# A change to a kernel

A Trainium2 kernel in raw Bass. Each change is traced through the code before it is run; then its result is given, and at the end why.

## The inputs

From the reference program:

~~~python
kernel_name = 'mk_adaln_ffn_d2_seqx_r8_3db213'
~~~

The reference program's inputs, by name, type and shape:

~~~text
x: float32 [128, 32, 256]
itok_B_0_7: int32 [128]
fside_8xS_0: float32 [8, 32]
itok_B_0_6: int32 [128]
L0_cond_weights: float32 [8, 32, 32]
L0_ffn_gate_w: float32 [8, 256]
L0_ffn_w1: float32 [8, 176, 256]
L0_ffn_w2: float32 [8, 256, 176]
L0_ffn_w3: float32 [8, 176, 256]
L0_ffn_sw1: float32 [352, 256]
L0_ffn_sw2: float32 [256, 352]
L0_ffn_sw3: float32 [352, 256]
L1_cond_W: float32 [256, 256]
L1_cond_A: float32 [8, 16, 256]
L1_cond_Bm: float32 [8, 256, 16]
L1_cond_scalings: float32 [8]
L1_ffn_w_gating: float32 [2, 256, 1024]
L1_ffn_w_linear: float32 [1024, 256]
~~~

## The kernel

This version passes the check below. Parts that the changes do not touch are left out, as marked.

~~~python
from contextlib import ExitStack
import numpy as np
import concourse.bass as bass
from concourse import mybir
F32 = mybir.dt.float32
F32R = mybir.dt.float32r
BF16 = mybir.dt.bfloat16
F8 = mybir.dt.float8e4
I32 = mybir.dt.int32
ALU = mybir.AluOpType
ACT = mybir.ActivationFunctionType
AX = mybir.AxisListType
P = 128
BATCH, CH, D = 128, 32, 256
TOK = BATCH * CH
TILES = TOK // P
GT = 4
GTOK = GT * P
GROUPS = TILES // GT
BPT = P // CH
E, INNER = 8, 176
SHARED = 2 * INNER
HALF = INNER // 2
SC = 118
SCH = [(0, SC), (SC, SC), (2 * SC, SHARED - 2 * SC)]
KC = D // P
HID = 1024
HC = HID // P
SLOT_TILES = 2 * TILES + E
PAIRS = SLOT_TILES // 2
WORDS = SLOT_TILES // 8
SHIFT = 15
W_STEPS = PAIRS // 2 - 2
TAIL = 2 * TILES
TROW = 34
C_ID, C_LOW, C_BLK, C_CH, C_N16, C_PART, C_DESC, C_EXCL, C_J = 0, 128, 256, 260, 261, 262, 264, 272, 336
C_PACK = C_J + SLOT_TILES
C_DUMP = C_PACK + SLOT_TILES
C_COLS = C_DUMP + E
FP8_MAX = 240.0
COND = ((0, 1), (2, 3))
def adaln_ffn(nc, subjects, adapters, consts, table, x, gate, sw13, sw2, rw13, rw2, l1w, scal, wgate, wlin, out, slots_in, slots_out):
# ... lines 43 to 48 left out
    with ctx:
        base = [(nc.sbuf_base + 63) // 64 * 64]
        def at(name, shape, dt, place=None):
            place = base if place is None else place
            size = int(np.prod(shape[1:])) * mybir.dt.size(dt)
            t = nc.alloc_sbuf_tensor_at(name, shape, dt, offset=place[0])
            place[0] += (size + 63) // 64 * 64
            return t
        def sem(name):
            return ctx.enter_context(nc.semaphore(name))
        def psum(name, shape, dt=F32):
            return ctx.enter_context(nc.psum_tensor(name, shape, dt))
        cst = at("cst", [P, C_COLS], F32)
        onesc = at("onesc", [P, 32], BF16)
        spare = at("spare", [P, 4], F32)
        zero = at("zero", [P, D], F32)
        xres = at("xres", [P, TILES, D], F32)
        prob = at("prob", [P, 2, TILES], F32)
# ... lines 67 to 124 left out
        def hidden(name, place):
            return (at("sil" + name, [SC, 2, GTOK], F32, place), at("hsf" + name, [SC, 2, GTOK], F32, place),
                    at("hsh" + name, [SC, 3, GTOK], F32R, place), at("hsl" + name, [SC, 3, GTOK], F32R, place))
# ... lines 128 to 156 left out
        d1 = at("d1", [P, E], F32, pq)
        d2 = at("d2", [P, E], F32, pq)
        d3 = at("d3", [P, E], F32, pq)
        padi = at("padi", [P, E], I32, pq)
        te1 = at("te1", [1, SLOT_TILES, E], F32, te_at)
        te2 = at("te2", [1, SLOT_TILES], F32, te_at)
        te3 = at("te3", [1, SLOT_TILES], F32, te_at)
        low5 = at("low5", [1, WORDS], F32, te_at)
        high3 = at("high3", [1, WORDS], F32, te_at)
        next2 = at("next2", [1, WORDS], F32, te_at)
        lowi = at("lowi", [1, WORDS], I32, te_at)
        highi = at("highi", [1, WORDS], I32, te_at)
        highs = at("highs", [1, WORDS], I32, te_at)
        assert pq[0] <= pa[0], (pq[0], pa[0])
        q = [after_routed - 8 * (KC * SHARED * E + 2 * D * E)]
        ga = at("ga", [P, 2, GT, D], F32, q)
        gb = at("gb", [P, 2, GT, D], F32, q)
        xm = at("xm", [P, 2, GT, D], F32, q)
        xmh = at("xmh", [P, KC, GTOK], F32R, q)
        xml = at("xml", [P, KC, GTOK], F32R, q)
        xaf = at("xaf", [P, GTOK], F32, q)
        xah = at("xah", [P, GTOK], F32R, q)
        xal = at("xal", [P, GTOK], F32R, q)
        h8 = at("h8", [P, 2, KC, GTOK], F8, q)
        gel = at("gel", [P, 2, GTOK], BF16, q)
        ff1 = at("ff1", [P, 2, GTOK], BF16, q)
        actb = at("actb", [P, 4, GTOK], BF16, q)
        act8 = at("act8", [P, HC, GTOK], F8, q)
        ob = at("ob", [P, GT, D], BF16, q)
        fin = at("fin", [P, 2, GT, D], F32, q)
        assert q[0] <= after_routed
        bank = [psum(f"bank{i}", [P, 512]) for i in range(8)]
        S = {}
        def s(name):
            if name not in S:
                S[name] = sem(name)
            return S[name]
        for name in ("ids_in subj_in const_in gate_in sw_in rows_ready zeroed c_link c_prep rowi_ready bd_ready "
                     "cond_done xt_ready T_done xtT_ready logit_psum logit_kept "
                     "m_sub m_exp r_ob r_rank r_link r_slots r_pads r_expert sw_hi sw_split scattered "
                     "xs_in xs_T xs_hi xs_split g_done u_done sil_ready h_ready hh_ready hs_split z_done z_added "
                     "rw_in rw_hi rw_split "
                     "xr_T xr_hi xr_split up_done silr_ready hr_ready hr_T hr_hi hr_split y_done y_kept "
                     "l1_in l1_hi l1_ready y_stored "
                     "comb_a comb_done xm_T xm_hi xm_split xa_done xa_m xa_hi xa_split H_done h8_ready "
                     "gate_done up2_done gel_ready ff1_ready act_ready act8_ready down_done ob_ready fin_ready last0 last1").split():
            s(name)
        x_in = [sem(f"x_in{g}") for g in range(GROUPS)]
        w_in = [sem(f"w_in{g}") for g in range(GROUPS)]
        xt_kept = [sem(f"xt_kept{k}") for k in range(2)]
        xg_in = [sem(f"xg_in{k}") for k in range(2)]
        y_out = [sem(f"y_out{k}") for k in range(2)]
        first_in = [sem(f"first_in{j}") for j in range(GT)]
        yg_in = [sem(f"yg_in{k}") for k in range(2)]
        o_out = [sem(f"o_out{k}") for k in range(2)]
        ident = cst[:, C_ID:C_ID + P]
        block = ctx.enter_context(nc.Block())
        @block.sync
        def _(sp):
            sp.dma_start(subj[:, :], subjects).then_inc(s("subj_in"), 16)
            sp.dma_start(cst[:, :], consts).then_inc(s("const_in"), 16)
            for g in range(GROUPS):
                if g in (1, 3, 5):
                    sp.wait_ge(w_in[g // 2], 16 * GT)
                sp.dma_start(xres[:, g * GT:(g + 1) * GT, :], x_t[g]).then_inc(x_in[g], 16)
                if g == 0:
                    sp.dma_start(gatew[:, :, :], gate).then_inc(s("gate_in"), 16)
                    sp.dma_start(scl[:, :], scal).then_inc(s("gate_in"), 16)
                    sp.dma_start(idi[:, :], adapters.partition_broadcast(P)).then_inc(s("ids_in"), 16)
            def keep_xt(i, k):
                sp.wait_ge(s("xt_ready"), i * GT + GT)
                sp.dma_start(xt[:, bass.ds(i * GT, GT), :], xtr[:, k]).then_inc(xt_kept[k], 16)
            with sp.Fori(0, GROUPS // 2 - 1) as half:
                for k in range(2):
                    keep_xt(half * 2 + k, k)
            sp.wait_ge(xt_kept[0], 16 * (GROUPS // 2 - 1))
            sp.dma_start(xs[:, :, :], xt[:, 0:GT, :]).then_inc(s("xs_in"), 16)
            for k in range(2):
                keep_xt(GROUPS - 2 + k, k)
            for k in range(2):
                sp.wait_ge(xt_kept[k], 16 * GROUPS // 2)
            sp.dma_start(w13raw[:, :, :].rearrange("p a f -> p (a f)"), rw13.rearrange("p a f -> p (a f)")).then_inc(s("rw_in"), 16)
            sp.dma_start(w2raw[:, :, :].rearrange("p a f -> p (a f)"), rw2.rearrange("p a f -> p (a f)")).then_inc(s("rw_in"), 16)
            with sp.Fori(1, GROUPS) as i:
                sp.wait_ge(s("xs_T"), i)
                sp.dma_start(xs[:, :, :], xt[:, bass.ds(i * GT, GT), :]).then_inc(s("xs_in"), 16)
            sp.wait_ge(s("scattered"), 16 * (2 * TILES + E))
            sp.wait_ge(s("xs_in"), 16 * GROUPS)
            sp.dma_start(xg[:, 0], sin_t[0]).then_inc(xg_in[0], 16)
            sp.dma_start(xg[:, 1], sin_t[1]).then_inc(xg_in[1], 16)
            sp.dma_start(l1st[:, :, :], l1w).then_inc(s("l1_in"), 16)
            for k in range(2):
                sp.wait_ge(s("xr_T"), k + 1)
                sp.dma_start(xg[:, k], sin_t[k + 2]).then_inc(xg_in[k], 16)
            with sp.Fori(1, PAIRS // 2 - 1) as half:
                i = half * 2
                for k in range(2):
                    sp.wait_ge(s("xr_T"), i + k + 1)
                    sp.dma_start(xg[:, k], sin_t[bass.ds(i + k + 2, 1)].rearrange("a p j f -> p (a j) f")).then_inc(xg_in[k], 16)
                    sp.wait_ge(s("y_kept"), i + k - 1)
                    sp.dma_start(sout_t[bass.ds(i + k - 2, 1)].rearrange("a p j f -> p (a j) f"), yr[:, k].rearrange("p (j f) -> p j f", j=2)).then_inc(y_out[k], 16)
                for st, src, cols in ((wgst, wgate, KC * 2 * HID // W_STEPS), (wlst, wlin, HC * D // W_STEPS)):
                    sp.dma_start(st[:, bass.ds(half * cols - cols, cols)], src[:, bass.ds(half * cols - cols, cols)]
                                 ).then_inc(s("l1_in"), 16)
            for i in range(PAIRS - 4, PAIRS):
                sp.wait_ge(s("y_kept"), i + 1)
                sp.dma_start(sout_t[i], yr[:, i % 2].rearrange("p (j f) -> p j f", j=2)).then_inc(y_out[i % 2], 16)
            for k in range(2):
                sp.wait_ge(y_out[k], 16 * PAIRS // 2)
            sp.sem_inc(s("y_stored"), 1)
            with sp.Fori(0, GROUPS // 2 - 1) as half:
                i = half * 2
                for k in range(2):
                    sp.wait_ge(s("fin_ready"), (i + k) * 2 + 2)
                    sp.dma_start(out_t[bass.ds(i + k, 1)].rearrange("a p j f -> p (a j) f"), fin[:, k]).then_inc(o_out[k], 16)
            sp.wait_ge(s("fin_ready"), 2 * GROUPS - 2)
            sp.dma_start(out_t[GROUPS - 2], fin[:, 0]).then_inc(o_out[0], 16)
            for h, ready in ((0, "last0"), (1, "last1")):
                sp.wait_ge(s(ready), 1)
                sp.dma_start(out_t[GROUPS - 1][:, 2 * h:2 * h + 2, :], fin[:, 1, 2 * h:2 * h + 2, :]).then_inc(o_out[1], 16)
            sp.wait_ge(o_out[0], 16 * GROUPS // 2)
            sp.wait_ge(o_out[1], 16 * GROUPS // 2 + 16)
        @block.gpsimd
        def _(pool):
            pool.memset(onesc[:, :], 1.0).then_inc(s("c_prep"), 1)
            pool.memset(onesb[:, :], 1.0).then_inc(s("c_prep"), 1)
            pool.memset(zero[:, :], 0.0).then_inc(s("c_prep"), 1)
            pool.wait_ge(s("rowi_ready"), 1)
            for g in range(GROUPS):
                for t in range(g * GT, (g + 1) * GT):
                    pool.indirect_dma_start(out=wrow[:, t, :], out_offset=None, in_=table,
                                            in_offset=bass.IndirectOffsetOnAxis(rowi[:, t:t + 1], 0)).then_inc(w_in[g], 16)
                if g >= 1:
                    pool.wait_ge(w_in[g - 1], 16 * GT)
                    pool.wait_ge(x_in[g - 1], 16)
                    pool.sem_inc(s("rows_ready"), 1)
            pool.wait_ge(w_in[GROUPS - 1], 16 * GT)
            pool.wait_ge(x_in[GROUPS - 1], 16)
            pool.sem_inc(s("rows_ready"), 1)
            pool.wait_ge(s("c_prep"), 3)
            pool.dma_start(tail, zero[:, :].unsqueeze(1).broadcast_to([P, SLOT_TILES - TAIL, D])).then_inc(s("zeroed"), 16)
            pool.wait_ge(s("r_slots"), 1)
            pool.wait_ge(s("zeroed"), 16)
            for k in range(2):
                pool.wait_ge(xt_kept[k], 16 * GROUPS // 2)
            for t in range(TILES):
                for k in range(2):
                    pool.indirect_dma_start(out=slots_in, out_offset=bass.IndirectOffsetOnAxis(slot[:, k, t:t + 1], 0),
                                            in_=xt[:, t, :], in_offset=None).then_inc(s("scattered"), 16)
            pool.wait_ge(s("r_pads"), 1)
            for e in range(E):
                pool.indirect_dma_start(out=slots_in, out_offset=bass.IndirectOffsetOnAxis(padi[:, e:e + 1], 0),
                                        in_=zero[:, :], in_offset=None).then_inc(s("scattered"), 16)
            pool.wait_ge(s("y_stored"), 1)
            def gather(g):
                if g >= 2:
                    pool.wait_ge(s("comb_done"), (g - 1) * GT)
                for j in range(GT):
                    for k, buf in enumerate((ga, gb)):
                        pool.indirect_dma_start(out=buf[:, g % 2, j, :], out_offset=None, in_=slots_out,
                                                in_offset=bass.IndirectOffsetOnAxis(slot[:, k, g * GT + j:g * GT + j + 1], 0)
                                                ).then_inc(yg_in[g % 2] if g else first_in[j], 16)
            def final(g):
                for h in range(2):
                    pool.wait_ge(s("ob_ready"), g * 2 + h + 1)
                    if h == 0 and g >= 2:
                        pool.wait_ge(o_out[g % 2], 16 * (g // 2))
                    pool.tensor_tensor(fin[:, g % 2, 2 * h:2 * h + 2, :].rearrange("p a b -> p (a b)"),
                                       xm[:, g % 2, 2 * h:2 * h + 2, :].rearrange("p a b -> p (a b)"),
                                       ob[:, 2 * h:2 * h + 2, :].rearrange("p a b -> p (a b)"), ALU.add
                                       ).then_inc(s("fin_ready"), 1)
            gather(0)
            gather(1)
            for g in range(GROUPS):
                if g >= 1:
                    final(g - 1)
                if g + 2 < GROUPS:
                    gather(g + 2)
        @block.scalar
        def _(act):
            act.wait_ge(w_in[1], 16 * GT)
            act.dma_start(swst[:, :], sw13).then_inc(s("sw_in"), 16)
            act.dma_start(sw2st[:, :], sw2).then_inc(s("sw_in"), 16)
            def conditioned(i, k):
                if not isinstance(i, int) or i >= 2:
                    act.wait_ge(xt_kept[k], i * 8 - 8 * k)
                    act.wait_ge(s("T_done"), i * 2 - 2)
                for j in range(GT):
                    act.wait_ge(s("cond_done"), i * GT + j // 2 * 2 + 2)
                    act.activation(xtr[:, k, j, :], bank[COND[k][j // 2]][:, (j % 2) * D:(j % 2 + 1) * D], ACT.Identity,
                                   bias=wrow[:, bass.ds(i * GT + j, 1), CH:CH + 1].rearrange("p a b -> p (a b)")
                                   ).then_inc(s("xt_ready"), 1)
# ... lines 349 to 351 left out
            act.activation(sw13h[:, :, :].rearrange("p a b -> p (a b)"), swst[:, :], ACT.Copy)
            act.activation(sw2h[:, :, :].rearrange("p a b -> p (a b)"), sw2st[:, :], ACT.Copy).then_inc(s("sw_hi"), 1)
            with act.Fori(1, GROUPS // 2) as half:
                for k in range(2):
                    conditioned(half * 2 + k, k)
            def shared_x_hi(i, first=False):
                act.wait_ge(s("xs_T"), i + 1)
                if not first:
                    act.wait_ge(s("u_done"), i * 3)
                for c in range(KC):
                    act.activation(xsh[:, c, :], bank[4 + c][:, :], ACT.Copy).then_inc(s("xs_hi"), 1)
            def shared_act(i, buffers=hidden_s, first=False):
                sil, hsf, hsh, _ = buffers
                for c, (_, rows) in enumerate(SCH):
                    b = c % 2
                    act.wait_ge(s("g_done"), i * 3 + c + 1)
                    if c >= 2:
                        act.wait_ge(s("h_ready"), i * 3 + c - 1)
                    act.activation(sil[0:rows, b, :], bank[b][0:rows, :], ACT.Silu).then_inc(s("sil_ready"), 1)
                    act.wait_ge(s("h_ready"), i * 3 + c + 1)
                    if c == 0 and not first:
                        act.wait_ge(s("z_done"), i * 2)
                    act.activation(hsh[0:rows, c, :], hsf[0:rows, b, :], ACT.Copy).then_inc(s("hh_ready"), 1)
            def routed_weight_hi(i):
                act.wait_ge(s("rw_in"), 32)
                act.activation(w13h[:, bass.ds(i, 1), :].rearrange("p a f -> p (a f)"),
                               w13raw[:, bass.ds(i, 1), :].rearrange("p a f -> p (a f)"), ACT.Copy)
                act.activation(w2h[:, bass.ds(i, 1), :].rearrange("p a f -> p (a f)"),
                               w2raw[:, bass.ds(i, 1), :].rearrange("p a f -> p (a f)"), ACT.Copy
                               ).then_inc(s("rw_hi"), 1)
            shared_x_hi(0, True)
            act.wait_ge(s("m_sub"), 1)
            act.activation(r2[:, :, :], r1[:, :, :], ACT.Exp).then_inc(s("m_exp"), 1)
            for k in range(2):
                act.wait_ge(xt_kept[k], 16 * GROUPS // 2)
            shared_act(0, first=True)
            shared_x_hi(1)
            routed_weight_hi(0)
            with act.Fori(1, GROUPS - 1) as i:
                shared_act(i)
                shared_x_hi(i + 1)
                routed_weight_hi(i)
            routed_weight_hi(GROUPS - 1)
            def routed_x_hi(i, k):
                act.wait_ge(s("xr_T"), i + 1)
                act.activation(xgh[:, k, :], bank[2 + k][:, :], ACT.Copy).then_inc(s("xr_hi"), 1)
            def routed_silu(i):
                for j in range(2):
                    act.wait_ge(s("up_done"), 2 * i + j + 1)
                    act.activation(silr[:, j, :], bank[j][:, 0:INNER], ACT.Silu).then_inc(s("silr_ready"), 1)
            def routed_h_hi(i):
                act.wait_ge(s("hr_T"), i + 1)
                act.activation(hrh[:, :], bank[4][0:HALF, :], ACT.Copy).then_inc(s("hr_hi"), 1)
            def routed_y(i, k, first=False):
                act.wait_ge(s("y_done"), i + 1)
                if not first:
                    act.wait_ge(y_out[k], i * 8 - 8 * k)
                act.activation(yr[:, k, :], bank[5 + k][:, :], ACT.Copy).then_inc(s("y_kept"), 1)
            act.wait_ge(s("scattered"), 16 * (2 * TILES + E))
            routed_x_hi(0, 0)
            routed_x_hi(1, 1)
            routed_silu(0)
            def routed(i, k, first=False):
                routed_h_hi(i - 1)
                routed_x_hi(i + 1, k)
                routed_silu(i)
                routed_y(i - 1, k, first)
            routed(1, 0, True)
            routed(2, 1, True)
            with act.Fori(1, PAIRS // 2 - 1) as half:
                for k in range(2):
                    routed(half * 2 + 1 + k, k)
            routed_h_hi(PAIRS - 2)
            routed_silu(PAIRS - 1)
            routed_y(PAIRS - 2, 0)
            routed_h_hi(PAIRS - 1)
            routed_y(PAIRS - 1, 1)
            act.wait_ge(s("l1_in"), 16 + 32 * W_STEPS)
            act.activation(l1h[:, :, :].rearrange("p a b -> p (a b)"), l1st[:, :, :].rearrange("p a b -> p (a b)"),
                           ACT.Copy).then_inc(s("l1_hi"), 1)
            act.wait_ge(s("y_stored"), 1)
            shared_act(GROUPS - 1, hidden_late)
            def x_hi(g, first=False):
                act.wait_ge(s("xm_T"), g + 1)
                if not first:
                    act.wait_ge(s("H_done"), g * 2)
                for c in range(KC):
                    act.activation(xmh[:, c, :], bank[4 + c][:, :], ACT.Copy).then_inc(s("xm_hi"), 1)
            def xa_hi(g):
                act.wait_ge(s("xa_m"), g + 1)
                act.activation(xah[:, :], xaf[:, :], ACT.Copy).then_inc(s("xa_hi"), 1)
            def gelu(g, c, first=False):
                b = c % 2
                act.wait_ge(s("gate_done"), g * HC + c + 1)
                if not first or c >= 2:
                    act.wait_ge(s("act_ready"), g * HC + c - 1)
                act.activation(gel[:, b, :], bank[b][:, :], ACT.Gelu_apprx_tanh).then_inc(s("gel_ready"), 1)
                act.wait_ge(s("up2_done"), g * HC + c + 1)
                act.activation(ff1[:, b, :], bank[2 + b][:, :], ACT.Copy).then_inc(s("ff1_ready"), 1)
            def down_out(g, h, first=False):
                act.wait_ge(s("down_done"), g * 2 + h + 1)
                if not first:
                    act.wait_ge(s("fin_ready"), g * 2 - 1 + h)
                act.activation(ob[:, 2 * h:2 * h + 2, :].rearrange("p a b -> p (a b)"), bank[6 + h][:, :],
                               ACT.Copy).then_inc(s("ob_ready"), 1)
            def ffn(g, first=False, last=False):
                for c in range(HC):
                    gelu(g, c, first)
                    if c == 5 and not last:
                        x_hi(g + 1)
                if not last:
                    xa_hi(g + 1)
                down_out(g, 0, first)
                down_out(g, 1, first)
            x_hi(0, True)
            xa_hi(0)
            ffn(0, first=True)
            with act.Fori(1, GROUPS - 1) as g:
                ffn(g)
            ffn(GROUPS - 1, last=True)
        @block.vector
        def _(dve):
            def stand(g, col):
                if not isinstance(g, int):
                    dve.tensor_copy(spare[:, col:col + 1], cst[:, 0:1])
            links = [0]
            def link(ins):
                links[0] += 1
                ins.then_inc(s("c_link"), 1)
                dve.wait_ge(s("c_link"), links[0])
# ... lines 482 to 486 left out
            def block_diagonal(i):
                if isinstance(i, int):
                    dve.wait_ge(w_in[i], 16 * GT)
                    dve.wait_ge(x_in[i], 16)
                else:
                    dve.wait_ge(s("rows_ready"), i + 1)
                if not isinstance(i, int) or i >= 1:
                    dve.wait_ge(s("cond_done"), i * GT)
                dve.tensor_tensor(
                    bd[:, :, :, :], wrow[:, bass.ds(i * GT, GT), 0:CH].unsqueeze(2).broadcast_to([P, GT, BPT, CH]),
                    cst[:, C_BLK:C_BLK + BPT].unsqueeze(1).unsqueeze(3).broadcast_to([P, GT, BPT, CH]), ALU.mult
                    ).then_inc(s("bd_ready"), 1)
            def keep_xT(i, first=False):
                if not first:
                    dve.wait_ge(s("logit_psum"), i)
                for h in range(2):
                    dve.wait_ge(s("T_done"), i * 2 + h + 1)
                    dve.tensor_copy(xtT[:, 2 * h:2 * h + 2].rearrange("p a b c -> p (a b c)"),
                                    bank[6 + h][:, :]).then_inc(s("xtT_ready"), 1)
            def keep_logits(i, bk=5):
                dve.wait_ge(s("logit_psum"), i + 1)
                dve.tensor_copy(logit[:, bass.ds(i * GT, GT), :].rearrange("p a b -> p (a b)"),
                                bank[bk][:, 0:GT * E]).then_inc(s("logit_kept"), 1)
            def keep_xT_logits(i, bk=5):
                keep_xT(i)
                keep_logits(i - 1, bk)
# ... lines 513 to 519 left out
            dve.wait_ge(s("sw_in"), 32)
            dve.wait_ge(s("sw_hi"), 1)
            dve.tensor_tensor(sw13l[:, :, :].rearrange("p a b -> p (a b)"), swst[:, :],
                              sw13h[:, :, :].bitcast(F32).rearrange("p a b -> p (a b)"), ALU.subtract)
            dve.tensor_tensor(sw2l[:, :, :].rearrange("p a b -> p (a b)"), sw2st[:, :],
                              sw2h[:, :, :].bitcast(F32).rearrange("p a b -> p (a b)"), ALU.subtract).then_inc(s("sw_split"), 1)
            with dve.Fori(1, GROUPS - 2) as i:
                block_diagonal(i + 2)
                keep_xT_logits(i)
            for i in range(GROUPS - 2, GROUPS):
                keep_xT_logits(i, 1)
            def shared_x_lo(i):
                for c in range(KC):
                    dve.wait_ge(s("xs_hi"), i * KC + c + 1)
                    dve.tensor_tensor(xsl[:, c, :], bank[4 + c][:, :], xsh[:, c, :].bitcast(F32),
                                      ALU.subtract).then_inc(s("xs_split"), 1)
            def shared_mul(i, chunks=range(3), buffers=hidden_s):
                sil, hsf, hsh, hsl = buffers
                for c in chunks:
                    rows, b = SCH[c][1], c % 2
                    dve.wait_ge(s("sil_ready"), i * 3 + c + 1)
                    dve.wait_ge(s("u_done"), i * 3 + c + 1)
                    dve.tensor_tensor(hsf[0:rows, b, :], sil[0:rows, b, :], bank[2 + b][0:rows, :],
                                      ALU.mult).then_inc(s("h_ready"), 1)
                    dve.wait_ge(s("hh_ready"), i * 3 + c + 1)
                    dve.tensor_tensor(hsl[0:rows, c, :], hsf[0:rows, b, :], hsh[0:rows, c, :].bitcast(F32),
                                      ALU.subtract).then_inc(s("hs_split"), 1)
            def add_shared(i):
                for h in range(2):
                    dve.wait_ge(s("z_done"), i * 2 + h + 1)
                    rows = xres[:, bass.ds(i * GT + 2 * h, 2), :].rearrange("p a b -> p (a b)")
                    dve.tensor_tensor(rows, rows, bank[6 + h][:, :], ALU.add).then_inc(s("z_added"), 1)
            def routed_weight_lo(i):
                dve.wait_ge(s("rw_hi"), i + 1)
                for raw, hi, lo in ((w13raw, w13h, w13l), (w2raw, w2h, w2l)):
                    ins = dve.tensor_tensor(lo[:, bass.ds(i, 1), :].rearrange("p a f -> p (a f)"),
                                            raw[:, bass.ds(i, 1), :].rearrange("p a f -> p (a f)"),
                                            hi[:, bass.ds(i, 1), :].bitcast(F32).rearrange("p a f -> p (a f)"), ALU.subtract)
                ins.then_inc(s("rw_split"), 1)
            def over_e(v):
                return v.unsqueeze(2).broadcast_to([P, TILES, E])
# ... lines 561 to 564 left out
            link(dve.tensor_reduce(s1[:, :], logit[:, :, :], AX.X, ALU.max))
            dve.tensor_tensor(r1[:, :, :], logit[:, :, :], over_e(s1[:, :]), ALU.subtract).then_inc(s("m_sub"), 1)
            dve.wait_ge(s("m_exp"), 1)
            link(dve.tensor_reduce(s2[:, :], r2[:, :, :], AX.X, ALU.add))
            link(dve.reciprocal(s1[:, :], s2[:, :]))
            link(dve.tensor_tensor(r3[:, :, :], r2[:, :, :], over_e(s1[:, :]), ALU.mult))
            def pick(scores, hot, top, tmp, near):
                link(dve.tensor_reduce(top, scores, AX.X, ALU.max))
                link(dve.tensor_tensor(tmp, scores, over_e(top), ALU.is_equal))
                link(dve.tensor_tensor(tmp, tmp, desc, ALU.mult))
                link(dve.tensor_reduce(near, tmp, AX.X, ALU.max))
                link(dve.tensor_tensor(hot, tmp, over_e(near), ALU.is_equal))
# ... lines 577 to 581 left out
            link(dve.tensor_tensor(ohb[:, :, :], oh1[:, :, :], oh2[:, :, :], ALU.add))
            with nc.allow_low_precision("counts up to 32 are exact in bfloat16"):
                dve.tensor_reduce(cntb[:, :], ohb[:, :, :].rearrange("p t e -> p e t"), AX.X, ALU.add).then_inc(s("r_ob"), 1)
            shared_mul(0, [2])
            shared_x_lo(1)
            dve.wait_ge(s("r_rank"), 1)
            link(dve.tensor_scalar(n1[:, :], bank[3][:, TILES * E:TILES * E + E], float(P - 1), None, ALU.add))
            link(dve.tensor_scalar(n2[:, :], n1[:, :], 7, None, ALU.arith_shift_right))
            link(dve.tensor_copy(nt[:, :], n2[:, :]))
            link(dve.tensor_tensor(nn[:, :, :], nt[:, :].unsqueeze(1).broadcast_to([P, E, E]),
# ... lines 592 to 600 left out
            link(dve.tensor_copy(slot[:, :, :], s3[:, :, :]))
            dve.sem_inc(s("r_slots"), 1)
            routed_weight_lo(0)
            add_shared(0)
# ... lines 605 to 610 left out
            link(dve.tensor_tensor(padi[:, :], d2[:, :], dump, ALU.add))
            dve.sem_inc(s("r_pads"), 1)
            link(dve.tensor_tensor(te1[:, :, :], cst[0:1, C_J:C_J + SLOT_TILES].unsqueeze(2).broadcast_to([1, SLOT_TILES, E]),
                                   end[0:1, :].unsqueeze(1).broadcast_to([1, SLOT_TILES, E]), ALU.is_ge))
            link(dve.tensor_reduce(te2[:, :], te1[:, :, :], AX.X, ALU.add))
            link(dve.tensor_scalar(te3[:, :], te2[:, :], float(E - 1), None, ALU.min))
            link(dve.tensor_tensor(te2[:, :], te3[:, :], cst[0:1, C_PACK:C_PACK + SLOT_TILES], ALU.mult))
            by_word = te2[:, :].rearrange("p (q m) -> p q m", m=8)
# ... lines 619 to 623 left out
            link(dve.scalar_tensor_tensor(highi[:, 0:WORDS - 1], next2[:, 1:WORDS], float(E ** 3), high3[:, 0:WORDS - 1],
                                          ALU.mult, ALU.add))
            link(dve.tensor_scalar(highs[:, :], highi[:, :], SHIFT, None, ALU.logical_shift_left))
            link(dve.tensor_tensor(tword[:, :], highs[:, :], lowi[:, :], ALU.bitwise_or))
            dve.sem_inc(s("r_expert"), 1)
            with dve.Fori(1, GROUPS - 1) as i:
                shared_mul(i)
                shared_x_lo(i + 1)
# ... lines 632 to 634 left out
            def routed_x_lo(i, k):
                dve.wait_ge(s("xr_hi"), i + 1)
                dve.tensor_tensor(xgl[:, k, :], bank[2 + k][:, :], xgh[:, k, :].bitcast(F32),
                                  ALU.subtract).then_inc(s("xr_split"), 1)
            def routed_mul(i):
                for j in range(2):
                    dve.wait_ge(s("silr_ready"), 2 * i + j + 1)
                    dve.tensor_tensor(hr[:, j, :], silr[:, j, :], bank[j][:, INNER:2 * INNER],
                                      ALU.mult).then_inc(s("hr_ready"), 1)
            def routed_h_lo(i):
                dve.wait_ge(s("hr_hi"), i + 1)
                dve.tensor_tensor(hrl[:, :], bank[4][0:HALF, :], hrh[:, :].bitcast(F32),
                                  ALU.subtract).then_inc(s("hr_split"), 1)
            routed_x_lo(0, 0)
            routed_x_lo(1, 1)
            routed_mul(0)
            with dve.Fori(0, PAIRS // 2 - 1) as half:
                for k in range(2):
                    i = half * 2 + 1 + k
# ... lines 654 to 667 left out
            def combine_a(g, k, j):
                dve.scalar_tensor_tensor(ga[:, k, j, :], ga[:, k, j, :], prob[:, 0, bass.ds(g * GT + j, 1)],
                                         xres[:, bass.ds(g * GT + j, 1), :].rearrange("p a b -> p (a b)"),
                                         ALU.mult, ALU.add).then_inc(s("comb_a"), 1)
            def combine_b(g, k, j):
                dve.wait_ge(s("comb_a"), g * GT + j + 1)
                dve.scalar_tensor_tensor(xm[:, k, j, :], gb[:, k, j, :], prob[:, 1, bass.ds(g * GT + j, 1)],
                                         ga[:, k, j, :], ALU.mult, ALU.add).then_inc(s("comb_done"), 1)
            def gathered(g, k):
                dve.wait_ge(yg_in[k], g * 64 + 64 * k)
            def x_lo(g):
                for c in range(KC):
                    dve.wait_ge(s("xm_hi"), g * KC + c + 1)
                    dve.tensor_tensor(xml[:, c, :], bank[4 + c][:, :], xmh[:, c, :].bitcast(F32),
                                      ALU.subtract).then_inc(s("xm_split"), 1)
            def xa_mask(g):
                nb = GT * BPT
                dve.wait_ge(s("xa_done"), g + 1)
                dve.tensor_tensor(xaf[:, :].rearrange("p (b c) -> p b c", b=nb), bank[4][:, :].rearrange("p (b c) -> p b c", b=nb),
                                  amask[:, bass.ds(g * nb, nb)].unsqueeze(2).broadcast_to([P, nb, CH]),
                                  ALU.mult).then_inc(s("xa_m"), 1)
            def xa_lo(g):
                dve.wait_ge(s("xa_hi"), g + 1)
                dve.tensor_tensor(xal[:, :], xaf[:, :], xah[:, :].bitcast(F32), ALU.subtract).then_inc(s("xa_split"), 1)
            def to_h8(g, k):
                for c in range(KC):
                    dve.wait_ge(s("H_done"), g * KC + c + 1)
                    stand(g, 1 + c)
                    dve.tensor_scalar(h8[:, k, c, :], bank[5 - c][:, :], FP8_MAX, -FP8_MAX, ALU.min, ALU.max,
                                      saturate=False).then_inc(s("h8_ready"), 1)
            def gated(g, c, first):
                b = c % 2
                dve.wait_ge(s("ff1_ready"), g * HC + c + 1)
                if c == 1 and not first:
                    dve.wait_ge(s("down_done"), g * 2)
                if c >= 4 or not first:
# ... lines 704 to 713 left out
            def to_act8(c):
                dve.tensor_scalar(act8[:, c, :], actb[:, c % 4, :], FP8_MAX, -FP8_MAX, ALU.min, ALU.max,
                                  saturate=False).then_inc(s("act8_ready"), 1)
# ... lines 717 to 749 left out
            ffn(0, 0, True, False)
            with dve.Fori(0, GROUPS // 2 - 1) as half:
                for k in range(2):
                    ffn(half * 2 + 1 + k, 1 - k, False, False)
# ... lines 754 to 763 left out
        def _(pe):
            def stand(g, bk):
                if not isinstance(g, int):
                    pe.matmul(bank[bk][0:32, 0:2], onesc[:, 0:32], onesc[:, 0:2], start=True, stop=True)
            def three(dst, ah, al, bh, bl, first, last):
                pe.matmul(dst, al, bh, start=first, stop=False, skip_group_check=True)
                pe.matmul(dst, ah, bl, start=False, stop=False, skip_group_check=True)
                return pe.matmul(dst, ah, bh, start=False, stop=last, skip_group_check=True)
            def shared_T(i, first=False):
                pe.wait_ge(s("xs_in"), (i + 1) * 16)
                if not first:
                    pe.wait_ge(s("xs_split"), i * KC)
                for c in range(KC):
                    for j in range(GT):
                        ins = pe.transpose(bank[4 + c][:, j * P:(j + 1) * P], xs[:, j, c * P:(c + 1) * P], ident)
                ins.then_inc(s("xs_T"), 1)
            def condition(i, k):
                pe.wait_ge(s("bd_ready"), i + 1)
                if not isinstance(i, int) or i >= 2:
                    pe.wait_ge(s("xt_ready"), i * GT - GT)
                for j in range(GT):
                    pe.matmul(bank[COND[k][j // 2]][:, (j % 2) * D:(j % 2 + 1) * D], bd[:, j].rearrange("p a b -> p (a b)"),
                              xres[:, bass.ds(i * GT + j, 1), :].rearrange("p a b -> p (a b)"),
                              start=True, stop=True).then_inc(s("cond_done"), 1)
            def transpose_xt(i, k, first=False):
                for h in range(2):
                    pe.wait_ge(s("xt_ready"), i * GT + 2 * h + 2)
                    if not first:
                        pe.wait_ge(s("xtT_ready"), i * 2)
                    for j in range(2 * h, 2 * h + 2):
                        for c in range(KC):
                            col = ((j - 2 * h) * KC + c) * P
                            ins = pe.transpose(bank[6 + h][:, col:col + P], xtr[:, k, j, c * P:(c + 1) * P], ident)
                    ins.then_inc(s("T_done"), 1)
            def router(i, first=False, bk=5):
                pe.wait_ge(s("gate_in"), 32)
                pe.wait_ge(s("xtT_ready"), i * 2 + 2)
                if not first:
                    pe.wait_ge(s("logit_kept"), i)
                for j in range(GT):
                    for c in range(KC):
                        ins = pe.matmul(bank[bk][:, j * E:(j + 1) * E], xtT[:, j, c, :], gatew[:, c, :],
                                        start=(c == 0), stop=(c == KC - 1), skip_group_check=True)
                ins.then_inc(s("logit_psum"), 1)
# ... lines 808 to 812 left out
            router(0, True)
            with pe.Fori(1, GROUPS // 2 - 1) as half:
                for k in range(2):
                    i = half * 2 + k
                    condition(i + 1, 1 - k)
                    transpose_xt(i, k)
                    router(i - 1)
            condition(GROUPS - 1, 1)
            transpose_xt(GROUPS - 2, 0)
            pe.wait_ge(s("logit_kept"), GROUPS - 3)
            shared_T(0, True)
            router(GROUPS - 3, bk=1)
            transpose_xt(GROUPS - 1, 1)
            router(GROUPS - 2, bk=1)
            router(GROUPS - 1, bk=1)
            def ranks():
                pe.wait_ge(s("r_ob"), 1)
                pe.wait_ge(s("h_ready"), 2)
                hot = ohb[:, :, :].rearrange("p t e -> p (t e)")
                pe.matmul(bank[3][:, 0:TILES * E], lowb[:, :], hot, start=True, stop=False, skip_group_check=True)
                pe.wait_ge(s("c_prep"), 3)
                for d in range(1, TILES):
                    pe.matmul(bank[3][:, d * E:TILES * E], onesb[:, :], hot[:, 0:(TILES - d) * E],
                              start=False, stop=(d == TILES - 1), skip_group_check=True)
                pe.matmul(bank[3][:, TILES * E:TILES * E + E], onesb[:, :], cntb[:, :], start=False, stop=True,
                          skip_group_check=True).then_inc(s("r_rank"), 1)
            def shared_up(i, first=False, parts=range(6)):
                if parts[0] == 0:
                    pe.wait_ge(s("xs_split"), (i + 1) * KC)
                for part in parts:
                    c, factor = part // 2, part % 2
                    r0, rows = SCH[c]
                    if part == 2 and first:
                        pe.wait_ge(s("logit_kept"), GROUPS)
                    if c >= 2 or not first:
                        pe.wait_ge(s("h_ready" if factor else "sil_ready"), i * 3 + (c - 1 if c >= 2 else 0))
                    col = factor * SHARED + r0
                    for k in range(KC):
                        ins = three(bank[2 * factor + c % 2][0:rows, :], sw13h[:, k, col:col + rows],
                                    sw13l[:, k, col:col + rows], xsh[:, k, :], xsl[:, k, :], k == 0, k == KC - 1)
                    ins.then_inc(s("u_done" if factor else "g_done"), 1)
            def shared_down(i, buffers=hidden_s, first=False, chunks=range(3)):
                _, _, hsh, hsl = buffers
                if not first:
                    pe.wait_ge(s("z_added"), i * 2)
                for c in chunks:
                    rows = SCH[c][1]
                    pe.wait_ge(s("hs_split"), i * 3 + c + 1)
                    for j in range(GT):
                        ins = three(bank[6 + j // 2][:, (j % 2) * D:(j % 2 + 1) * D],
                                    hsh[0:rows, c, j * P:(j + 1) * P], hsl[0:rows, c, j * P:(j + 1) * P],
                                    sw2h[0:rows, c, :], sw2l[0:rows, c, :], c == 0 and j % 2 == 0, c == 2)
                        if c == 2 and j % 2 == 1:
                            ins.then_inc(s("z_done"), 1)
            pe.wait_ge(s("sw_split"), 1)
            shared_up(0, True)
            shared_T(1)
            ranks()
            shared_down(0, first=True)
            pe.wait_ge(s("r_slots"), 1)
            with pe.Fori(1, GROUPS - 1) as i:
                shared_up(i)
                shared_T(i + 1)
                shared_down(i)
            def routed_T(i, k, first=False):
                pe.wait_ge(xg_in[k], i * 8 + 16 - 8 * k)
                if not first:
                    pe.wait_ge(s("xr_split"), i - 1)
                for j in range(2):
                    for c in range(KC):
                        col = (j * KC + c) * P
                        ins = pe.transpose(bank[2 + k][:, col:col + P], xg[:, k, j, c * P:(c + 1) * P], ident)
                ins.then_inc(s("xr_T"), 1)
            def routed_up(i, k, experts, first=False):
                pe.wait_ge(s("xr_split"), i + 1)
                if not first:
                    pe.wait_ge(s("hr_ready"), 2 * i)
                for j in range(2):
                    for c in range(KC):
                        x_at = slice((j * KC + c) * P, (j * KC + c + 1) * P)
                        wh, wl = (w[:, bass.ds(experts[j], 1), c * SHARED:(c + 1) * SHARED].rearrange("p a f -> p (a f)")
                                  for w in (w13h, w13l))
                        ins = three(bank[j][:, 0:SHARED], xgh[:, k, x_at], xgl[:, k, x_at], wh, wl, c == 0, c == KC - 1)
                    ins.then_inc(s("up_done"), 1)
            def routed_hT(i, first=False):
                pe.wait_ge(s("hr_ready"), 2 * i + 2)
                if not first:
                    pe.wait_ge(s("hr_split"), i)
                for j in range(2):
                    for c in range(2):
                        col = (j * 2 + c) * P
                        ins = pe.transpose(bank[4][0:HALF, col:col + P], hr[:, j, c * HALF:(c + 1) * HALF], ident)
                ins.then_inc(s("hr_T"), 1)
            def routed_down(i, k, experts, first=False):
                pe.wait_ge(s("hr_split"), i + 1)
                if not first:
                    pe.wait_ge(s("y_kept"), i - 1)
                for j in range(2):
                    for c in range(2):
                        h_at = slice((j * 2 + c) * P, (j * 2 + c + 1) * P)
                        wh, wl = (w[:, bass.ds(experts[j], 1), c * D:(c + 1) * D].rearrange("p a f -> p (a f)")
                                  for w in (w2h, w2l))
                        ins = three(bank[5 + k][:, j * D:(j + 1) * D], hrh[:, h_at], hrl[:, h_at], wh, wl,
                                    c == 0 and j == 0, c == 1)
                ins.then_inc(s("y_done"), 1)
            def experts_of(q):
                word = pe.value_load(tword[0:1, bass.ds(q, 1)], min_val=0, max_val=E ** 10 - 1)
                one = [(word // E ** m) % E for m in range(10)]
                return [one[m:m + 2] for m in range(0, 10, 2)]
            def routed(n, k, before, now, first=False):
                routed_hT(n - 1, n == 1 if first else False)
                routed_T(n + 1, k)
                routed_up(n, 1 - k, now)
                routed_down(n - 1, k, before, first)
            pe.wait_ge(s("r_expert"), 1)
            ex = experts_of(0)
            routed_T(0, 0, True)
            routed_T(1, 1, True)
            pe.wait_ge(s("rw_split"), GROUPS)
            routed_up(0, 0, ex[0], True)
            for m in range(4):
                routed(1 + m, m % 2, ex[m], ex[m + 1], m < 2)
            with pe.Fori(1, WORDS - 1) as q:
                ex = experts_of(q)
                for m in range(4):
                    routed(q * 4 + 1 + m, m % 2, ex[m], ex[m + 1])
            ex = experts_of(WORDS - 1)
            for m in range(2):
                routed(PAIRS - 3 + m, m % 2, ex[m], ex[m + 1])
            routed_hT(PAIRS - 2)
            routed_up(PAIRS - 1, 1, ex[3])
            routed_down(PAIRS - 2, 0, ex[2])
            routed_hT(PAIRS - 1)
            shared_up(GROUPS - 1, parts=[0])
            routed_down(PAIRS - 1, 1, ex[3])
            def mid_T(g, k, first=False):
                if not first:
                    pe.wait_ge(s("comb_done"), (g + 1) * GT)
                    pe.wait_ge(s("h8_ready"), g * KC)
                for j in range(GT):
                    if first:
                        pe.wait_ge(s("comb_done"), j + 1)
                    for c in range(KC):
                        ins = pe.transpose(bank[4 + c][:, j * P:(j + 1) * P], xm[:, k, j, c * P:(c + 1) * P], ident)
                ins.then_inc(s("xm_T"), 1)
            def adapters_down(g):
                pe.wait_ge(s("xm_split"), (g + 1) * KC)
                for c in range(KC):
                    ins = three(bank[4][:, :], l1h[:, 2, c * P:(c + 1) * P], l1l[:, 2, c * P:(c + 1) * P],
                                xmh[:, c, :], xml[:, c, :], c == 0, c == KC - 1)
                ins.then_inc(s("xa_done"), 1)
            def linear(g, o):
                if o == 1:
                    pe.wait_ge(s("xa_m"), g + 1)
                o_at = slice(o * P, (o + 1) * P)
                for c in range(KC):
                    three(bank[5 - o][:, :], l1h[:, c, o_at], l1l[:, c, o_at], xmh[:, c, :], xml[:, c, :], c == 0, False)
            def adapters_up(g):
                pe.wait_ge(s("xa_split"), g + 1)
                for o in range(KC):
                    o_at = slice(o * P, (o + 1) * P)
                    three(bank[5 - o][:, :], l1h[:, 3, o_at], l1l[:, 3, o_at], xah[:, :], xal[:, :], False, True
                          ).then_inc(s("H_done"), 1)
            def ffn_up(g, k, c, first):
                b = c % 2
                if c == 0:
                    pe.wait_ge(s("h8_ready"), (g + 1) * KC)
                if c >= 2 or not first:
                    pe.wait_ge(s("ff1_ready"), g * HC + c - 1)
                stand(g, b)
                for half, bk, done in ((0, b, "gate_done"), (1, 2 + b, "up2_done")):
                    for kk in range(KC):
                        ins = pe.matmul(bank[bk][:, :], wg8[:, kk, half, c * P:(c + 1) * P], h8[:, k, kk, :],
                                        start=(kk == 0), stop=(kk == KC - 1))
                    ins.then_inc(s(done), 1)
            def ffn_down(g, half, first, chunks=range(HC)):
                if chunks[0] == 0:
                    if not first:
                        pe.wait_ge(s("ob_ready"), g * 2)
                    elif half == 0:
                        pe.wait_ge(s("z_added"), 2 * GROUPS)
                last = isinstance(g, int) and g == GROUPS - 1
                if not last:
                    pe.wait_ge(s("act8_ready"), g * HC + (chunks[-1] + 1 if half == 0 else HC))
                    stand(g, 6 if half == 0 and chunks[0] == 0 else 7)
                for c in chunks:
                    if last:
                        pe.wait_ge(s("act8_ready"), g * HC + (c + 1 if half == 0 else HC))
                    for j in range(2 * half, 2 * half + 2):
                        ins = pe.matmul(bank[6 + half][:, (j % 2) * D:(j % 2 + 1) * D], act8[:, c, j * P:(j + 1) * P],
                                        wl8[:, c, :], start=(c == 0 and j % 2 == 0), stop=(c == HC - 1),
                                        skip_group_check=True)
                if chunks[-1] == HC - 1:
                    ins.then_inc(s("down_done"), 1)
            shared_up(GROUPS - 1, parts=range(1, 6))
            pe.wait_ge(s("y_kept"), PAIRS)
            shared_down(GROUPS - 1, hidden_late)
            pe.wait_ge(s("l1_ready"), 2)
            mid_T(0, 0, True)
# ... lines 1012 to 1015 left out
            def ffn(g, k, first=False, last=False):
                for c in range(HC):
                    ffn_up(g, k, c, first)
                    if c == 5 and not last:
                        ffn_down(g, 0, first, range(0, 2))
                        mid_T(g + 1, 1 - k)
                if last:
                    ffn_down(g, 0, first)
                else:
                    ffn_down(g, 0, first, range(2, 5))
                    adapters_down(g + 1)
# ... lines 1027 to 1031 left out
            ffn(0, 0, first=True)
            with pe.Fori(0, GROUPS // 2 - 1) as half:
                for k in range(2):
                    ffn(half * 2 + 1 + k, 1 - k)
            ffn(GROUPS - 1, 1, last=True)
def _constants():
    c = np.zeros((P, C_COLS), np.float32)
    p = np.arange(P)
    c[:, C_ID:C_ID + P] = np.eye(P)
    c[:, C_LOW:C_LOW + P] = p[:, None] < p[None, :]
    c[:, C_BLK:C_BLK + BPT] = (p // CH)[:, None] == np.arange(BPT)[None]
    c[:, C_CH] = p % CH
    c[:, C_N16] = p // 16
    c[:, C_DESC:C_DESC + E] = E - np.arange(E)
    c[:, C_EXCL:C_EXCL + E * E] = (np.arange(E)[None, :] < np.arange(E)[:, None]).reshape(1, -1)
    c[:, C_J:C_PACK] = np.arange(SLOT_TILES)
    c[:, C_PART] = p - (P - 1)
    c[:, C_DUMP:] = (SLOT_TILES + np.arange(E))[None, :] * P + p[:, None]
    c[:, C_PACK:C_DUMP] = E ** (np.arange(SLOT_TILES) % 8 % 5)
    return c
def _by_partition(a, parts=P):
    k = a.shape[-2] // parts
    a = a.reshape(*a.shape[:-2], k, parts, a.shape[-1])
    return np.moveaxis(a, -2, 0)
def kernel(x, itok_B_0_7, fside_8xS_0, itok_B_0_6, L0_cond_weights, L0_ffn_gate_w, L0_ffn_w1, L0_ffn_w2, L0_ffn_w3,
           L0_ffn_sw1, L0_ffn_sw2, L0_ffn_sw3, L1_cond_W, L1_cond_A, L1_cond_Bm, L1_cond_scalings, L1_ffn_w_gating,
           L1_ffn_w_linear):
    import concourse.bacc as bacc
    from concourse.bass_utils import run_bass_kernel_spmd
    f = np.float32
# ... lines 1062 to 1086 left out
    for name, a in ins.items():
        a = np.ascontiguousarray(a)
        arrays[f"in_{name}"] = a
        args.append(nc.dram_tensor(f"in_{name}", a.shape, mybir.dt.from_np(a.dtype), kind="ExternalInput").ap())
    out = nc.dram_tensor("out_x", (TOK, D), F32, kind="ExternalOutput").ap()
    slots_in = nc.dram_tensor("slots_in", ((SLOT_TILES + E) * P, D), F32).ap()
    slots_out = nc.dram_tensor("slots_out", (SLOT_TILES * P, D), F32).ap()
# ... lines 1094 to 1097 left out
~~~

## The check

Each version is built for the chip and then run in the instruction-level simulator with its race detector on. The run must end, and the outputs must be finite and agree with the reference within bounds. A version can fail by a data race, a semaphore race, a deadlock, NaN or inf, wrong values, a read of memory that it has not written, or a refusal by the build. The simulator fills memory that was never written with NaN and refuses most reads of bytes that still belong to an earlier tile.

## Change 1, to the kernel above

~~~diff
--- before.py
+++ after.py
@@ -193,7 +193,7 @@
             return S[name]
         for name in ("ids_in subj_in const_in gate_in sw_in rows_ready zeroed c_link c_prep rowi_ready bd_ready "
                      "cond_done xt_ready T_done xtT_ready logit_psum logit_kept "
-                     "m_sub m_exp r_ob r_rank r_link r_slots r_pads r_expert sw_hi sw_split scattered "
+                     "padded m_sub m_exp r_ob r_rank r_link r_slots r_pads r_expert sw_hi sw_split scattered "
                      "xs_in xs_T xs_hi xs_split g_done u_done sil_ready h_ready hh_ready hs_split z_done z_added "
                      "rw_in rw_hi rw_split "
                      "xr_T xr_hi xr_split up_done silr_ready hr_ready hr_T hr_hi hr_split y_done y_kept "
@@ -240,11 +240,12 @@
             with sp.Fori(1, GROUPS) as i:
                 sp.wait_ge(s("xs_T"), i)
                 sp.dma_start(xs[:, :, :], xt[:, bass.ds(i * GT, GT), :]).then_inc(s("xs_in"), 16)
-            sp.wait_ge(s("scattered"), 16 * (2 * TILES + E))
+            sp.wait_ge(s("scattered"), 16 * (2 * TILES + E - 2))
             sp.wait_ge(s("xs_in"), 16 * GROUPS)
             sp.dma_start(xg[:, 0], sin_t[0]).then_inc(xg_in[0], 16)
             sp.dma_start(xg[:, 1], sin_t[1]).then_inc(xg_in[1], 16)
             sp.dma_start(l1st[:, :, :], l1w).then_inc(s("l1_in"), 16)
+            sp.wait_ge(s("padded"), 16 * 2)
             for k in range(2):
                 sp.wait_ge(s("xr_T"), k + 1)
                 sp.dma_start(xg[:, k], sin_t[k + 2]).then_inc(xg_in[k], 16)
@@ -306,7 +307,7 @@
             pool.wait_ge(s("r_pads"), 1)
             for e in range(E):
                 pool.indirect_dma_start(out=slots_in, out_offset=bass.IndirectOffsetOnAxis(padi[:, e:e + 1], 0),
-                                        in_=zero[:, :], in_offset=None).then_inc(s("scattered"), 16)
+                                        in_=zero[:, :], in_offset=None).then_inc(s("scattered" if e < E - 2 else "padded"), 16)
             pool.wait_ge(s("y_stored"), 1)
             def gather(g):
                 if g >= 2:
@@ -407,7 +408,7 @@
                 if not first:
                     act.wait_ge(y_out[k], i * 8 - 8 * k)
                 act.activation(yr[:, k, :], bank[5 + k][:, :], ACT.Copy).then_inc(s("y_kept"), 1)
-            act.wait_ge(s("scattered"), 16 * (2 * TILES + E))
+            act.wait_ge(s("scattered"), 16 * (2 * TILES + E - 2))
             routed_x_hi(0, 0)
             routed_x_hi(1, 1)
             routed_silu(0)
@@ -853,7 +854,7 @@
                     ins.then_inc(s("u_done" if factor else "g_done"), 1)
             def shared_down(i, buffers=hidden_s, first=False, chunks=range(3)):
                 _, _, hsh, hsl = buffers
-                if not first:
+                if not first and chunks[0] == 0:
                     pe.wait_ge(s("z_added"), i * 2)
                 for c in chunks:
                     rows = SCH[c][1]
@@ -870,10 +871,13 @@
             ranks()
             shared_down(0, first=True)
             pe.wait_ge(s("r_slots"), 1)
-            with pe.Fori(1, GROUPS - 1) as i:
+            with pe.Fori(1, GROUPS - 2) as i:
                 shared_up(i)
                 shared_T(i + 1)
                 shared_down(i)
+            shared_up(GROUPS - 2)
+            shared_T(GROUPS - 1)
+            shared_down(GROUPS - 2, chunks=range(2))
             def routed_T(i, k, first=False):
                 pe.wait_ge(xg_in[k], i * 8 + 16 - 8 * k)
                 if not first:
@@ -926,8 +930,10 @@
                 routed_down(n - 1, k, before, first)
             pe.wait_ge(s("r_expert"), 1)
             ex = experts_of(0)
+            pe.wait_ge(s("h_ready"), (GROUPS - 1) * 3)
             routed_T(0, 0, True)
             routed_T(1, 1, True)
+            shared_down(GROUPS - 2, chunks=[2])
             pe.wait_ge(s("rw_split"), GROUPS)
             routed_up(0, 0, ex[0], True)
             for m in range(4):
~~~

### Trace

1. The hunks in order.
 - Names: adds the semaphore `padded`.
 - SP: the `scattered` wait falls from 16*72 to 16*70. A `padded` wait for 32 follows the loads of `xg[:, 0]`, `xg[:, 1]` and `l1st`, and precedes `sin_t[2]`.
 - Pool: pad scatters e = 6, 7 raise `padded` instead of `scattered`.
 - ACT: the `scattered` wait before `routed_x_hi(0, 0)` falls to 16*70.
 - `shared_down`: the `z_added` wait runs only when `chunks[0] == 0`.
 - PE loop: the trips become i = 1..5. Group 6 is written out, with `shared_down(6)` limited to chunks 0 and 1 (banks 6, 7).
 - PE after `experts_of(0)`: an `h_ready` wait for 21, then `routed_T(0)` and `routed_T(1)` (banks 2, 3), then chunk 2 of `shared_down(6)`.

2. Constants: TILES = 32, GROUPS = 8, E = 8, SLOT_TILES = 72, PAIRS = 36, WORDS = 9, KC = 2. Pool issues 64 token scatters and 8 pad scatters. With e < 6 the `scattered` total is 70*16 = 1120, exactly what SP and ACT wait for. `padded` totals 32, exactly SP's wait. Both waits ask for the full sum of their increments, so no subset of completions can meet them. The Trainium skill's DMA page says only the full count shows that data landed, and both meet that.

3. Semaphore supply: about 90 names plus 32 listed ones stays under the 256 on the core, of which some are reserved. The new one is created by `s(name)` in the same loop. This closes.

4. Can `sin_t[0]` or `sin_t[1]` read rows that pads 6 or 7 write? These loads cover slot tiles 0..3. A pad scatter for expert e writes the unused rows of that expert's last tile, or the dump tile `(SLOT_TILES + e) * P + p`, which is tile 78 or 79. Expert 6's region starts after the tiles of experts 0..5. With 8192 assignments over 8 experts, those six hold far more than four tiles unless routing collapses. The pads of 6 and 7 therefore land well past tile 3, or in the dump. Real addresses are disjoint from the two early loads.

5. Would a detector that treats an indirect destination as the whole tensor object? The passing code issues 64 scatters into `slots_in` and then the pad scatters with no wait on `scattered` between them. The Trainium skill's DMA page says one queue does not order the completion of two DMAs. A whole-tensor view without a queue exemption would object there already. The printed lines do not show how the detector treats a load on another queue, so some risk remains.

6. Later loads: `sin_t[2]` and `sin_t[3]` come after `padded` 32 on SP, and the Fori loads follow in SP program order. Every read of tile 4 and above is ordered after all pads.

7. Do the last two pad DMAs read SBUF that is written early? They read `zero`, allocated from `base`, and `padi`, allocated from `pq`. SP now writes `xg` and `l1st`, and ACT writes `xgh`, before anything waits on `padded`. Whether one of these overlays `padi` depends on places in lines 67 to 124 and 128 to 156, which are left out. The assert `pq[0] <= pa[0]` shows only that `pq` ends below `pa`. Not decided by printed lines.

8. PE loop trips. i = 1: `shared_up(1)`, `shared_T(2)`, `shared_down(1)` waits `z_added` 2. i = 3: waits 6. i = 5: waits 10. Unrolled 6: `shared_up(6)`, `shared_T(7)`, then `z_added` 12, as before. `chunks=[2]` skips that wait, but chunks 0 and 1 already passed it on the same engine.

9. Accumulation in banks 6, 7 across the gap: the start flag is at c == 0 and even j. Chunk 2 continues with start False and raises `z_done` at j = 1, 3. The intervening transposes write only banks 2 and 3, so their zero regions do not reach banks 6 or 7. The open sums survive, and `z_done` reaches 14.

10. Are banks 2 and 3 free for `routed_T(0)` and `routed_T(1)`? Group 6 puts u of chunks 0, 2 in bank 2 and of chunk 1 in bank 3. DVE reads them in `shared_mul` and raises `h_ready`, 3 per group. Seven groups give 21, and the new wait is `(GROUPS - 1) * 3` = 21. Group 7 cannot raise it further yet, since its `shared_up` is later. The reads of both banks are done. `routed_up` still follows chunk 2.

11. Is there a cycle? `routed_T(0)` needs `xg_in[0]` 16, so `scattered` 1120 and `xs_in` 128. The last `xs` load needs `xs_T` 7, given by `shared_T(6)`. The pads need `r_pads`, which DVE raises before its shared loop. `h_ready` 21 needs ACT's group 6 silu and `hh_ready`; ACT's c = 0 copy waits `z_done` 12, raised by group 5. DVE's `add_shared(6)` waits `z_done` 14, from chunk 2 after the transposes. The two first transposes have `first=True` and wait on no DVE work past the loop. Lines 632 to 634 are left out, but an `add_shared(6)` there waits for chunk 2, and the counts from DVE that PE needs to reach and run chunk 2, `h_ready` 21 and `hs_split` 21, are raised in `shared_mul(6)`, earlier in the same DVE trip. No cycle.

12. `sp.wait_ge(s("padded"), 32)` sits before SP's `xr_T` waits. Pool issues both DMAs once `r_pads` is up and needs no later SP event. This closes.

13. The earlier `xr_T` also frees ACT to write `xgh` while PE still reads `hsh`, `hsl` and `sw2h` of group 6 in chunk 2. Formerly `xr_T` implied that `shared_down(6)` was finished. Does `xgh` share bytes with `hidden_s`? The existence of `hidden_late` hints that the routed or later phases reuse some memory, but the places of `xgh` and `hidden_s` are in left-out lines. `silr` waits `up_done`, which follows chunk 2, so only `xgh` and the second `xg` loads are newly early. `xg` itself was already written before `shared_down(6)` had to finish, so it cannot overlay those operands. Undecided for `xgh`.

14. Weighing. Counts, banks, accumulation flags and waits all hold in the printed lines. What could fail is a data race: `padi` under an early routed write, `xgh` over the hidden buffers, or a conservative view of `slots_in`. None follows from a printed line. The riskiest new access is `routed_T` into banks 2 and 3 ahead of chunk 2, closed by the `h_ready` wait for 21. The forecast is a pass, with a data race as the main alternative.

Verdict before the run: it passes the check (chance of passing: 64 in 100).

### Result

The version passed the check.

## Why change 1 passed

A near version failed with a data race:

~~~text
PsumBankConflict: PSUM bank conflict (core 0): PE WRITE(bank2) and the earlier DVE READ(bank2) both use PSUM bank 2, partitions 0-31, and nothing orders them: the earlier instruction is DVE instruction #164 and engine PE is only synchronized with DVE instructions through #163.
Prior Instruction I-1724 : DVE TensorTensor wait:S[u_done]>=R[DVE_tmp_1720] out=[dt.float32@hsf_99_set:[[1024, 116], [1, 512]]] in=[dt.float32@sil_98_set:[[1024, 116], [1, 512]], dt.float32@bank2_set:[[512, 116], [1, 512]]] op=AluOpType.mult  update:S[h_ready]++1
[cut]
~~~

From that version to this one:

~~~diff
--- before.py
+++ after.py
@@ -409,5 +409,5 @@
                     act.wait_ge(y_out[k], i * 8 - 8 * k)
                 act.activation(yr[:, k, :], bank[5 + k][:, :], ACT.Copy).then_inc(s("y_kept"), 1)
-            act.wait_ge(s("scattered"), 16 * (2 * TILES + E))
+            act.wait_ge(s("scattered"), 16 * (2 * TILES + E - 2))
             routed_x_hi(0, 0)
             routed_x_hi(1, 1)
@@ -931,4 +931,5 @@
             pe.wait_ge(s("r_expert"), 1)
             ex = experts_of(0)
+            pe.wait_ge(s("h_ready"), (GROUPS - 1) * 3)
             routed_T(0, 0, True)
             routed_T(1, 1, True)
~~~

The easiest place to break is PSUM bank 2. Group 6 of the shared phase puts u of chunks 0 and 2 there (`bank[2 * factor + c % 2]`), and DVE reads it in `shared_mul` as `bank[2 + b]`, raising `h_ready` once per chunk. The change moves `routed_T(0, 0, True)`, which writes bank 2 with no `xr_split` wait, ahead of chunk 2 of `shared_down`. That chunk's wait `hs_split` >= 6*3+3 = 21 used to put PE behind the last of these reads, since `hs_split` follows `h_ready` in `shared_mul`.

With `shared_down(GROUPS - 2, chunks=range(2))`, PE has waited only for `hs_split` 20. The near version stopped there: its message names PE's write of bank 2 against DVE instruction #164, a `TensorTensor` mult with 116 rows, `SCH[2]`'s size, that raises `h_ready`, and says PE is synchronized only through #163.

The line `pe.wait_ge(s("h_ready"), (GROUPS - 1) * 3)` asks for 21, the full count of seven groups, so chunk 2's read is finished. The other differing line, ACT's `scattered` wait, does not bear on bank 2: in the near version it asked for 16*72 = 1152, while `scattered` totals 1120, a separate fault that the message does not report. The deciding rule is the message's: two engines on one bank and quadrant must be ordered. The Trainium skill's PSUM page states the same hazard for the chip.

Bank 6 and 7 sums stay open across the transposes, which start only banks 2 and 3, so their accumulation bits survive.

The trace in hindsight. The forecast was right. Step 10 decided it: bank 2 is read last by chunk 2's multiply, and 7*3 = 21 closes it. Step 3 miscounts: the string holds 81 names with `padded`, and the lists make 30 semaphores, not 32; 111 is still under the 256 on the core, of which some are reserved, so its conclusion stands. Steps 7 and 13 rested on left-out lines for the places of `padi`, `xgh` and `hidden_s`; the pass shows no race there in the simulator. Step 5 left open how the detector sees `slots_in`; the pass settles that these early loads beside the last two pad scatters are accepted. Step 4's argument for disjoint rows rests on routing that does not collapse; a collapsed routing was not run. Step 11 assumed what lines 632 to 634 hold, and the run ended, so no deadlock lay there.

To carry over. When part of an accumulation is moved behind a write to other PSUM banks, find which reads of those banks the moved part's waits had covered, and check that a remaining or new wait reaches the count of the last such read.
